# A change to a kernel

A Trainium2 kernel in raw Bass. Each change is traced through the code before it is run; then its result is given, and at the end why.

## The inputs

The reference program's inputs, by name, type and shape:

~~~text
x: float32 [8, 256, 1024]
condB_codebook: float32 [8]
itok_B_0_15: int32 [8]
L0_cond_weight: float32 [1024, 1024]
L0_cond_scale_log: float32 [1024, 8, 1]
L0_cond_lora_A: float32 [64, 1024]
L0_cond_lora_B: float32 [1024, 64]
L1_cond_W: float32 [1024, 1024]
L1_cond_lora_A: float32 [16, 1024, 16]
L1_cond_lora_B: float32 [16, 16, 1024]
~~~

## The kernel

This version passes the check below.

~~~python
import concourse.bass as bass
from concourse import mybir
from contextlib import ExitStack
P = 128
def two_layers(nc, xT, codebook, adapter, weightT, scale_log, lora0_a, lora0_bT, w1, lora1_a, lora1_b, out):
    f32, f32r, i32, u8 = mybir.dt.float32, mybir.dt.float32r, mybir.dt.int32, mybir.dt.uint8
    ALU, ACT, AX = mybir.AluOpType, mybir.ActivationFunctionType, mybir.AxisListType
    NB = xT.shape[0]
    D = w1.shape[0]
    DT = D // P
    TOK = xT.shape[2] // DT
    TT = TOK // P
    NA, _, _, R1 = lora1_a.shape
    R0 = lora0_bT.shape[0]
    G = scale_log.shape[1] // DT
    HB = D // 2
    QI = 2
    QC = QI * P
    OP = 2
    NQ = DT // QI
    NJ = DT // OP
    STEPS = NQ * NJ
    SE = OP * QC
    NL = codebook.shape[1]
    assert 2 * R0 == P and NB * R1 == P and 8 * R1 == P and OP * QC == 512 and NL == 8 and G == DT
    ctx = ExitStack()
    def sem(name):
        return ctx.enter_context(nc.semaphore(name))
    def sb(stack, name, shape, dt):
        return stack.enter_context(nc.sbuf_tensor(name, shape, dt))
    with ctx:
        NS = DT + 3
        early = ExitStack()
        stage = sb(early, "stage", [P, NS, D], f32)
        early.close()
        m_hi = sb(ctx, "m_hi", [P, DT, D], f32r)
        m_lo = sb(ctx, "m_lo", [P, DT, D], f32r)
        u_hi = sb(ctx, "u_hi", [P, DT, NB * R1], f32r)
        u_lo = sb(ctx, "u_lo", [P, DT, NB * R1], f32r)
        one = ExitStack()
        a0_hi = sb(one, "a0_hi", [P, D], f32r)
        a0_lo = sb(one, "a0_lo", [P, D], f32r)
        b0_hl = sb(one, "b0_hl", [P, D], f32r)
        delta = sb(one, "delta", [P, 3, SE], f32)
        wraw = sb(one, "wraw", [P, 2, OP, QC], f32)
        norm = sb(one, "norm", [P, 3, SE], f32)
        quan = sb(one, "quan", [P, 3, SE], f32)
        upper = sb(one, "upper", [P, SE], f32)
        mask = sb(one, "mask", [P, 2, NL - 1, SE], u8)
        a1_hi = sb(one, "a1_hi", [P, DT, NB * R1], f32r)
        a1_lo = sb(one, "a1_lo", [P, DT, NB * R1], f32r)
        ident = sb(one, "ident", [P, P], f32)
        ident_r = sb(one, "ident_r", [P, P], f32r)
        cbn = sb(one, "cbn", [P, NL], f32)
        cbt = sb(one, "cbt", [P, NL], f32)
        cbmax = sb(one, "cbmax", [P, 2], f32)
        thr = sb(one, "thr", [P, NL - 1], f32)
        brk = sb(one, "brk", [P, NL - 1], f32)
        negbrk = sb(one, "negbrk", [P, NL - 1], f32)
        scale = sb(one, "scale", [P, DT * G], f32)
        rscale = sb(one, "rscale", [P, DT * G], f32)
        ex = sb(one, "ex", [P, 3, DT * G], f32)
        ki = sb(one, "ki", [P, 2, DT * G], i32)
        kb = sb(one, "kb", [P, 2, DT * G], i32)
        weff_hi = sb(one, "weff_hi", [P, 2, OP, QC], f32r)
        weff_lo = sb(one, "weff_lo", [P, 2, OP, QC], f32r)
        ut = sb(one, "ut", [P, QC], f32)
        w_hi = sb(one, "w_hi", [P, DT, D], f32r)
        w_lo = sb(one, "w_lo", [P, DT, D], f32r)
        one.close()
        x_raw = sb(ctx, "x_raw", [P, 2, DT * TOK], f32)
        b_raw = sb(ctx, "b_raw", [P, D], f32)
        x_hi = sb(ctx, "x_hi", [P, 2, DT, TOK], f32r)
        x_lo = sb(ctx, "x_lo", [P, 2, DT, TOK], f32r)
        b_hl = sb(ctx, "b_hl", [P, 2, D], f32r)
        u_st = sb(ctx, "u_st", [P, 2, DT, 4, 2, R1], f32r)
        p_hl = sb(ctx, "p_hl", [P, 2, TOK], f32r)
        y = sb(ctx, "y", [P, 2, D], f32)
        acc = [ctx.enter_context(nc.psum_tensor(f"acc{i}", [P, HB], f32)) for i in range(4)]
        ps_u = ctx.enter_context(nc.psum_tensor("ps_u", [P, HB], f32))
        ps_t = ctx.enter_context(nc.psum_tensor("ps_t", [P, HB], f32))
        ps_d = [ctx.enter_context(nc.psum_tensor(f"ps_d{i}", [P, OP, QC], f32)) for i in range(2)]
        codebook_in = sem("codebook_in")
        scale_log_in = sem("scale_log_in")
        staged_in = [sem(f"staged_in{i}") for i in range(NS)]
        weight_in = [sem(f"weight_in{i}") for i in range(2)]
        x_in = [sem(f"x_in{i}") for i in range(2)]
        b_in = sem("b_in")
        y_out = [sem(f"y_out{i}") for i in range(2)]
        ident_made = sem("ident_made")
        brk_ready = sem("brk_ready")
        scale_ready = sem("scale_ready")
        diag_added = sem("diag_added")
        hi_made = sem("hi_made")
        lo_made_v = sem("lo_made_v")
        lo_made_g = sem("lo_made_g")
        vchain = sem("vchain")
        gchain = sem("gchain")
        delta_mm = sem("delta_mm")
        delta_sb = sem("delta_sb")
        wsum = sem("wsum")
        norm_ready = sem("norm_ready")
        mask_ready = sem("mask_ready")
        select_done = sem("select_done")
        weff_ready = sem("weff_ready")
        weff_hi_ready = sem("weff_hi_ready")
        weff_lo_ready = sem("weff_lo_ready")
        weff_used = sem("weff_used")
        m_acc = sem("m_acc")
        m_hi_ready = sem("m_hi_ready")
        m_lo_ready = sem("m_lo_ready")
        ut_mm = sem("ut_mm")
        ut_sb = sem("ut_sb")
        u_back = sem("u_back")
        u_hi_ready = sem("u_hi_ready")
        u_lo_ready = sem("u_lo_ready")
        x_hi_ready = sem("x_hi_ready")
        x_lo_ready = sem("x_lo_ready")
        b_hi_ready = sem("b_hi_ready")
        b_lo_ready = sem("b_lo_ready")
        u_st_ready = sem("u_st_ready")
        p_mm = sem("p_mm")
        p_hi_ready = sem("p_hi_ready")
        p_lo_ready = sem("p_lo_ready")
        y_mm = sem("y_mm")
        y_act = sem("y_act")
        y_dve = sem("y_dve")
        block = ctx.enter_context(nc.Block())
        W = [("w", t) for t in range(DT)]
        STAGED = ["b0", "a0"] + W[:3] + ["a1"] + W[3:]
        BY_POOL = ["b0", "a0"] + W[:3]
        BY_VECTOR = ["a1"] + W[3:]
        AT = {item: n for n, item in enumerate(STAGED)}
        MASK_ORDER = [0, 4, 1, 5, 2, 6, 3]
        def stage_wait(eng, item):
            eng.wait_ge(staged_in[AT[item]], 16 * {"b0": 2, "a0": 2, "a1": NB}.get(item, 1))
        def high_wait(eng, item):
            eng.wait_ge(hi_made, AT[item] + 1)
        def low_wait(eng, item):
            if item in BY_POOL:
                eng.wait_ge(lo_made_g, BY_POOL.index(item) + 1)
            else:
                eng.wait_ge(lo_made_v, BY_VECTOR.index(item) + 1)
        @block.sync
        def _(sp):
            def load(item):
                s, done = stage[:, AT[item], :], staged_in[AT[item]]
                if item in ("b0", "a0"):
                    src = {"b0": lora0_bT, "a0": lora0_a}[item]
                    sp.dma_start(s[0:R0, :], src).then_inc(done, 16)
                    sp.dma_start(s[R0:P, :], src).then_inc(done, 16)
                elif item == "a1":
                    s4 = s.rearrange("p (t b r) -> p t b r", t=DT, b=NB)
                    for b in range(NB):
                        e = sp.value_load(adapter[0:1, b:b + 1], min_val=0, max_val=NA - 1)
                        sp.dma_start(s4[:, :, b, :], lora1_a[bass.ds(e, 1), :, :, :].rearrange(
                            "a p t r -> (a p) t r")).then_inc(done, 16)
                else:
                    sp.dma_start(s, w1[item[1] * P:(item[1] + 1) * P, :]).then_inc(done, 16)
            def load_weight(k):
                q, j = k // NJ, k % NJ
                if k >= 2:
                    sp.wait_ge(wsum, k - 1)
                sp.dma_start(wraw[:, k % 2, :, :], weightT[j, :, :, q * QC:(q + 1) * QC]
                             ).then_inc(weight_in[k % 2], 16)
            sp.dma_start(ex[:, 0, :], scale_log).then_inc(scale_log_in, 16)
            load("b0")
            load("a0")
            sp.dma_start(cbt[:], codebook).then_inc(codebook_in, 16)
            load_weight(0)
            load(("w", 0))
            load(("w", 1))
            load_weight(1)
            load("a1")
            for t in range(2, DT):
                load(("w", t))
            for k in range(2, STEPS):
                load_weight(k)
            def load_x(b, slot):
                sp.dma_start(x_raw[:, slot, :], xT[bass.ds(b, 1), :, :].rearrange(
                    "b p c -> (b p) c")).then_inc(x_in[slot], 16)
            def load_b(b):
                e = sp.value_load(adapter[0:1, bass.ds(b, 1)], min_val=0, max_val=NA - 1)
                src = lora1_b[bass.ds(e, 1), :, :].rearrange("a r n -> (a r) n")
                for g in range(P // R1):
                    sp.dma_start(b_raw[g * R1:(g + 1) * R1, :], src).then_inc(b_in, 16)
            def store(b, tt, done):
                sp.wait_ge(y_act, done)
                sp.wait_ge(y_dve, done)
                sp.dma_start(out[bass.ds(b * TT + tt, 1), :, :].rearrange("t p n -> (t p) n"),
                             y[:, tt, :]).then_inc(y_out[tt], 16)
            sp.wait_ge(delta_mm, STEPS)
            sp.wait_ge(weff_ready, STEPS)
            load_x(0, 0)
            sp.wait_ge(weff_lo_ready, STEPS)
            sp.wait_ge(weff_hi_ready, STEPS)
            load_x(1, 1)
            load_b(0)
            for b in range(NB):
                if b + 1 < NB:
                    sp.wait_ge(b_hi_ready, b + 1)
                    sp.wait_ge(b_lo_ready, b + 1)
                    load_b(b + 1)
                if b + 2 < NB:
                    sp.wait_ge(x_hi_ready, b + 1)
                    sp.wait_ge(x_lo_ready, b + 1)
                    load_x(b + 2, b % 2)
                for tt in range(TT):
                    store(b, tt, b * TT + tt + 1)
            for tt in range(TT):
                sp.wait_ge(y_out[tt], 16 * NB)
        @block.gpsimd
        def _(pool):
            g = nc.gpsimd
            chain = [0]
            def link(ins):
                chain[0] += 1
                ins.then_inc(gchain, 1)
                pool.wait_ge(gchain, chain[0])
            link(g.memset(ident[:], 0.0))
            g.affine_select(out=ident[:], in_=ident[:], compare_op=ALU.not_equal, fill=1.0, base=0,
                            pattern=[[-1, P]], channel_multiplier=1).then_inc(ident_made, 1)
            pool.wait_ge(ident_made, 1)
            def diag(t):
                stage_wait(pool, ("w", t))
                d = stage[:, AT[("w", t)], t * P:(t + 1) * P]
                g.tensor_tensor(d, d, ident[:], ALU.add).then_inc(diag_added, 1)
            def low(item, dst, hi, rows=slice(0, P)):
                high_wait(pool, item)
                g.tensor_tensor(dst, stage[rows, AT[item], :], hi.bitcast(f32), ALU.subtract).then_inc(lo_made_g, 1)
            low("b0", b0_hl[R0:P, :], b0_hl[R0:P, :], slice(R0, P))
            low_wait(pool, "b0")
            diag(0)
            low("a0", a0_lo[:], a0_hi[:])
            diag(1)
            diag(2)
            for t in range(3):
                low(("w", t), w_lo[:, t, :], w_hi[:, t, :])
            for t in range(3, DT):
                diag(t)
            def sc(k):
                q, j = k // NJ, k % NJ
                s = scale[:].rearrange("p (t g) -> p t g", g=G)[:, j * OP:(j + 1) * OP, q * QI:(q + 1) * QI]
                return s.unsqueeze(3).broadcast_to([P, OP, QI, P])
            def dequantise(k):
                v = quan[:, k % 3, :]
                v4 = v.rearrange("p (t g c) -> p t g c", t=OP, g=QI)
                pool.wait_ge(select_done, 9 * (k + 1))
                link(g.tensor_tensor(v, v, norm[:, k % 3, :], ALU.subtract))
                link(g.tensor_tensor(v, v, norm[:, k % 3, :], ALU.add))
                link(g.tensor_tensor(v4, v4, sc(k), ALU.mult))
                pool.wait_ge(delta_sb, k + 1)
                g.tensor_tensor(v, v, delta[:, k % 3, :], ALU.add).then_inc(weff_ready, 1)
            def low_weff(k):
                pool.wait_ge(weff_hi_ready, k + 1)
                if k >= 2:
                    pool.wait_ge(weff_used, k - 1)
                g.tensor_tensor(weff_lo[:, k % 2, :, :].rearrange("p t c -> p (t c)"), quan[:, k % 3, :],
                                weff_hi[:, k % 2, :, :].rearrange("p t c -> p (t c)").bitcast(f32),
                                ALU.subtract).then_inc(weff_lo_ready, 1)
            pool.wait_ge(scale_ready, 1)
            for k in range(STEPS):
                if k:
                    low_weff(k - 1)
                dequantise(k)
            low_weff(STEPS - 1)
        @block.scalar
        def _(act):
            a = nc.scalar
            def high(item, dst):
                n = AT[item]
                stage_wait(act, item)
                if item[0] == "w":
                    act.wait_ge(diag_added, item[1] + 1)
                a.activation(dst, stage[:, n, :], ACT.Copy).then_inc(hi_made, 1)
            def copy_delta(k):
                act.wait_ge(delta_mm, k + 1)
                if k >= 3:
                    act.wait_ge(weff_ready, k - 2)
                a.activation(delta[:, k % 3, :], ps_d[k % 2][:].rearrange("p t c -> p (t c)"), ACT.Copy,
                             scale=0.5).then_inc(delta_sb, 1)
            def masks(k):
                act.wait_ge(norm_ready, k + 1)
                if k >= 2:
                    act.wait_ge(select_done, 9 * (k - 1))
                for i in MASK_ORDER:
                    a.activation(mask[:, k % 2, i, :], norm[:, k % 3, :], ACT.Sign,
                                 bias=negbrk[:, i:i + 1]).then_inc(mask_ready, 1)
            def high_weff(k):
                act.wait_ge(weff_ready, k + 1)
                if k >= 2:
                    act.wait_ge(weff_used, k - 1)
                    act.wait_ge(weff_lo_ready, k - 1)
                a.activation(weff_hi[:, k % 2, :, :].rearrange("p t c -> p (t c)"), quan[:, k % 3, :],
                             ACT.Copy).then_inc(weff_hi_ready, 1)
            def high_m(q):
                for i in range(QI):
                    for h in range(2):
                        act.wait_ge(m_acc, 4 * q + 2 * i + h + 1)
                        a.activation(m_hi[:, q * QI + i, h * HB:(h + 1) * HB], acc[2 * i + h][:],
                                     ACT.Copy).then_inc(m_hi_ready, 1)
            def take_ut(q):
                act.wait_ge(ut_mm, q + 1)
                if q:
                    act.wait_ge(u_back, q)
                a.activation(ut[:], ps_u[:, 0:QC], ACT.Copy).then_inc(ut_sb, 1)
            def high_u(q):
                act.wait_ge(u_back, q + 1)
                a.activation(u_hi[:, q * QI:(q + 1) * QI, :],
                             ps_t[:, 0:QC].rearrange("p (t c) -> p t c", t=QI), ACT.Copy).then_inc(u_hi_ready, 1)
            high("b0", b0_hl[:])
            high("a0", a0_hi[:])
            act.wait_ge(ident_made, 1)
            a.activation(ident_r[:], ident[:], ACT.Copy).then_inc(ident_made, 1)
            high(("w", 0), w_hi[:, 0, :])
            high(("w", 1), w_hi[:, 1, :])
            copy_delta(0)
            high(("w", 2), w_hi[:, 2, :])
            act.wait_ge(brk_ready, 1)
            for k in range(STEPS + 2):
                if k + 1 < STEPS:
                    copy_delta(k + 1)
                if k < STEPS:
                    masks(k)
                if k == 0:
                    high("a1", a1_hi[:].rearrange("p t c -> p (t c)"))
                    high(("w", 3), w_hi[:, 3, :])
                if k == 1:
                    high(("w", 4), w_hi[:, 4, :])
                    high(("w", 5), w_hi[:, 5, :])
                if k == 2:
                    high(("w", 6), w_hi[:, 6, :])
                    high(("w", 7), w_hi[:, 7, :])
                if k >= 2:
                    high_weff(k - 2)
                if k >= 2 + NJ and (k - 2) % NJ == 0:
                    high_m((k - 2) // NJ - 1)
                    take_ut((k - 2) // NJ - 1)
                if k >= 3 + NJ and (k - 3) % NJ == 0:
                    high_u((k - 3) // NJ - 1)
            def high_x(b):
                act.wait_ge(x_in[b % 2], 16 * (b // 2 + 1))
                if b >= 2:
                    act.wait_ge(y_mm, 2 * TT * (b - 1))
                a.activation(x_hi[:, b % 2, :, :].rearrange("p t c -> p (t c)"), x_raw[:, b % 2, :],
                             ACT.Copy).then_inc(x_hi_ready, 1)
            def high_b(b):
                act.wait_ge(b_in, 16 * (P // R1) * (b + 1))
                if b >= 2:
                    act.wait_ge(y_mm, 2 * TT * (b - 1))
                a.activation(b_hl[:, b % 2, :], b_raw[:], ACT.Copy).then_inc(b_hi_ready, 1)
            def stack_u(b):
                if b >= 2:
                    act.wait_ge(p_mm, b - 1)
                for c, u in enumerate((u_hi, u_lo)):
                    src = u[:, :, b * R1:(b + 1) * R1].bitcast(f32).unsqueeze(2).broadcast_to([P, DT, 4, R1])
                    a.activation(u_st[:, b % 2, :, :, c, :], src, ACT.Copy).then_inc(u_st_ready, 1)
            act.wait_ge(weff_lo_ready, STEPS)
            high_x(0)
            high_m(NQ - 1)
            take_ut(NQ - 1)
            high_u(NQ - 1)
            act.wait_ge(u_hi_ready, NQ)
            act.wait_ge(u_lo_ready, NQ)
            stack_u(0)
            high_b(0)
            for b in range(NB):
                if b + 1 < NB:
                    high_x(b + 1)
                    stack_u(b + 1)
                act.wait_ge(p_mm, b + 1)
                if b >= 2:
                    act.wait_ge(y_mm, 2 * TT * (b - 1))
                a.activation(p_hl[:, b % 2, :], ps_u[:, 0:TOK], ACT.Copy).then_inc(p_hi_ready, 1)
                if b + 1 < NB:
                    high_b(b + 1)
                for tt in range(TT):
                    act.wait_ge(y_mm, 2 * (b * TT + tt) + 1)
                    if b:
                        act.wait_ge(y_out[tt], 16 * b)
                    a.activation(y[:, tt, 0:HB], acc[2 * tt][:], ACT.Copy).then_inc(y_act, 1)
        @block.vector
        def _(dve):
            v = nc.vector
            chain = [0]
            def link(ins):
                chain[0] += 1
                ins.then_inc(vchain, 1)
                dve.wait_ge(vchain, chain[0])
            def low(item, dst, hi):
                high_wait(dve, item)
                v.tensor_tensor(dst, stage[:, AT[item], :], hi.bitcast(f32), ALU.subtract).then_inc(lo_made_v, 1)
            x_, r_, p_ = ex[:, 0, :], ex[:, 1, :], ex[:, 2, :]
            dve.wait_ge(scale_log_in, 16)
            link(v.tensor_scalar(x_, x_, -104.0, 89.5, ALU.max, ALU.min))
            link(v.tensor_scalar(ki[:, 1, :], x_, 1.4426950408889634, None, ALU.mult))
            link(v.tensor_copy(p_, ki[:, 1, :]))
            link(v.scalar_tensor_tensor(out=r_, in0=p_, scalar=-0.693359375, in1=x_, op0=ALU.mult, op1=ALU.add))
            link(v.scalar_tensor_tensor(out=r_, in0=p_, scalar=2.12194440e-4, in1=r_, op0=ALU.mult, op1=ALU.add))
            link(v.tensor_scalar(p_, r_, 1.0 / 5040, None, ALU.mult))
            for c in (1.0 / 720, 1.0 / 120, 1.0 / 24, 1.0 / 6, 0.5, 1.0):
                link(v.scalar_tensor_tensor(out=p_, in0=p_, scalar=c, in1=r_, op0=ALU.add, op1=ALU.mult))
            link(v.tensor_scalar(p_, p_, 1.0, None, ALU.add))
            link(v.tensor_scalar(ki[:, 0, :], ki[:, 1, :], 1, None, ALU.arith_shift_right))
            link(v.tensor_tensor(ki[:, 1, :], ki[:, 1, :], ki[:, 0, :], ALU.subtract))
            link(v.tensor_scalar(kb[:], ki[:], 127.0, None, ALU.add))
            link(v.tensor_scalar(kb[:], kb[:], 23, None, ALU.logical_shift_left))
            link(v.tensor_tensor(p_, p_, kb[:, 0, :].bitcast(f32), ALU.mult))
            link(v.tensor_tensor(scale[:], p_, kb[:, 1, :].bitcast(f32), ALU.mult))
            v.reciprocal(rscale[:], scale[:]).then_inc(scale_ready, 1)
            dve.wait_ge(scale_ready, 1)
            dve.wait_ge(codebook_in, 16)
            link(v.tensor_scalar(cbn[:], cbt[:], -1.0, None, ALU.mult))
            link(v.tensor_tensor(cbn[:], cbn[:], cbt[:], ALU.max))
            link(v.reduce_max(cbmax[:, 0:1], cbn[:], AX.X))
            link(v.tensor_scalar(cbmax[:, 0:1], cbmax[:, 0:1], 1e-8, None, ALU.max))
            link(v.reciprocal(cbmax[:, 1:2], cbmax[:, 0:1]))
            link(v.tensor_scalar(cbn[:], cbt[:], cbmax[:, 1:2], None, ALU.mult))
            link(v.tensor_tensor(thr[:], cbn[:, 0:NL - 1], cbn[:, 1:NL], ALU.add))
            link(v.tensor_scalar(thr[:], thr[:], 0.5, None, ALU.mult))
            link(v.tensor_copy(brk[:, 3:4], thr[:, 3:4]))
            link(v.tensor_tensor(brk[:, 1:2], thr[:, 1:2], brk[:, 3:4], ALU.min))
            link(v.tensor_tensor(brk[:, 5:6], thr[:, 5:6], brk[:, 3:4], ALU.max))
            link(v.tensor_tensor(brk[:, 2:5:2], thr[:, 2:5:2], brk[:, 1:4:2], ALU.max))
            link(v.tensor_tensor(brk[:, 2:5:2], brk[:, 2:5:2], brk[:, 3:6:2], ALU.min))
            link(v.tensor_tensor(brk[:, 0:1], thr[:, 0:1], brk[:, 1:2], ALU.min))
            link(v.tensor_tensor(brk[:, 6:7], thr[:, 6:7], brk[:, 5:6], ALU.max))
            v.tensor_scalar(negbrk[:], brk[:], -1.0, None, ALU.mult).then_inc(brk_ready, 1)
            def normalise(k):
                q, j = k // NJ, k % NJ
                dve.wait_ge(delta_sb, k + 1)
                dve.wait_ge(weight_in[k % 2], 16 * (k // 2 + 1))
                if k >= 3:
                    dve.wait_ge(weff_ready, k - 2)
                n = norm[:, k % 3, :]
                v.tensor_tensor(n, delta[:, k % 3, :], wraw[:, k % 2, :, :].rearrange("p t c -> p (t c)"),
                                ALU.add).then_inc(wsum, 1)
                dve.wait_ge(wsum, k + 1)
                n4 = n.rearrange("p (t g c) -> p t g c", t=OP, g=QI)
                r = rscale[:].rearrange("p (t g) -> p t g", g=G)[:, j * OP:(j + 1) * OP, q * QI:(q + 1) * QI]
                v.tensor_tensor(n4, n4, r.unsqueeze(3).broadcast_to([P, OP, QI, P]),
                                ALU.mult).then_inc(norm_ready, 1)
            def select(k):
                lower = quan[:, k % 3, :]
                if k >= 3:
                    dve.wait_ge(weff_lo_ready, k - 2)
                    dve.wait_ge(weff_hi_ready, k - 2)
                done = 9 * k
                if k:
                    dve.wait_ge(select_done, done)
                v.tensor_copy(lower, cbn[:, 0:1].broadcast_to([P, SE])).then_inc(select_done, 1)
                v.tensor_copy(upper[:], cbn[:, 4:5].broadcast_to([P, SE])).then_inc(select_done, 1)
                done += 2
                for n, i in enumerate(MASK_ORDER):
                    dve.wait_ge(mask_ready, 7 * k + n + 1)
                    dve.wait_ge(select_done, done + n - 1 + (i == 3))
                    dst = upper[:] if i > 3 else lower
                    data = upper[:] if i == 3 else cbn[:, i + 1:i + 2].broadcast_to([P, SE])
                    v.copy_predicated(dst, mask[:, k % 2, i, :], data).then_inc(select_done, 1)
            def low_m(q):
                for i in range(QI):
                    for h in range(2):
                        n = 4 * q + 2 * i + h + 1
                        dve.wait_ge(m_hi_ready, n)
                        s = slice(h * HB, (h + 1) * HB)
                        v.tensor_tensor(m_lo[:, q * QI + i, s], acc[2 * i + h][:],
                                        m_hi[:, q * QI + i, s].bitcast(f32), ALU.subtract).then_inc(m_lo_ready, 1)
            def low_u(q):
                dve.wait_ge(u_hi_ready, q + 1)
                v.tensor_tensor(u_lo[:, q * QI:(q + 1) * QI, :],
                                ps_t[:, 0:QC].rearrange("p (t c) -> p t c", t=QI),
                                u_hi[:, q * QI:(q + 1) * QI, :].bitcast(f32), ALU.subtract).then_inc(u_lo_ready, 1)
            def low_w(t):
                low(("w", t), w_lo[:, t, :], w_hi[:, t, :])
            normalise(0)
            for k in range(STEPS + 1):
                if k + 1 < STEPS:
                    normalise(k + 1)
                if k < STEPS:
                    select(k)
                if k == 0:
                    low("a1", a1_lo[:].rearrange("p t c -> p (t c)"), a1_hi[:].rearrange("p t c -> p (t c)"))
                    low_w(3)
                if k == 1:
                    low_w(4)
                    low_w(5)
                if k == 2:
                    low_w(6)
                    low_w(7)
                if k >= 1 + NJ and (k - 1) % NJ == 0 and k < STEPS:
                    low_m((k - 1) // NJ - 1)
                if k >= 2 + NJ and (k - 2) % NJ == 0:
                    low_u((k - 2) // NJ - 1)
            def low_x(b):
                dve.wait_ge(x_hi_ready, b + 1)
                v.tensor_tensor(x_lo[:, b % 2, :, :].rearrange("p t c -> p (t c)"), x_raw[:, b % 2, :],
                                x_hi[:, b % 2, :, :].rearrange("p t c -> p (t c)").bitcast(f32),
                                ALU.subtract).then_inc(x_lo_ready, 1)
            def low_b(b):
                dve.wait_ge(b_hi_ready, b + 1)
                v.tensor_tensor(b_hl[P // 2:P, b % 2, :], b_raw[P // 2:P, :],
                                b_hl[P // 2:P, b % 2, :].bitcast(f32), ALU.subtract).then_inc(b_lo_ready, 1)
            low_x(0)
            low_m(NQ - 1)
            low_u(NQ - 1)
            low_b(0)
            for b in range(NB):
                if b + 1 < NB:
                    low_x(b + 1)
                dve.wait_ge(p_hi_ready, b + 1)
                for g in (1, 3):
                    s = slice(32 * g, 32 * g + 32)
                    v.tensor_tensor(p_hl[s, b % 2, :], ps_u[s, 0:TOK], p_hl[s, b % 2, :].bitcast(f32),
                                    ALU.subtract).then_inc(p_lo_ready, 1)
                if b + 1 < NB:
                    low_b(b + 1)
                for tt in range(TT):
                    dve.wait_ge(y_mm, 2 * (b * TT + tt) + 2)
                    if b:
                        dve.wait_ge(y_out[tt], 16 * b)
                    v.tensor_copy(y[:, tt, HB:D], acc[2 * tt + 1][:]).then_inc(y_dve, 1)
        @block.tensor
        def _(pe):
            t_ = nc.tensor
            def delta_product(k):
                q, j = k // NJ, k % NJ
                if k >= 2:
                    pe.wait_ge(delta_sb, k - 1)
                for t in range(OP):
                    rows = b0_hl[:, (j * OP + t) * P:(j * OP + t + 1) * P]
                    for n, a0 in enumerate((a0_hi, a0_lo)):
                        last = t_.matmul(ps_d[k % 2][:, t, :], rows, a0[:, q * QC:(q + 1) * QC],
                                         start=(n == 0), stop=(n == 1))
                last.then_inc(delta_mm, 1)
            def w_ready(t):
                high_wait(pe, ("w", t))
                low_wait(pe, ("w", t))
            def accumulate(k):
                q, j = k // NJ, k % NJ
                first, last_step = j == 0, j == NJ - 1
                pe.wait_ge(weff_hi_ready, k + 1)
                pe.wait_ge(weff_lo_ready, k + 1)
                if q == 0:
                    for t in range(OP):
                        w_ready(j * OP + t)
                for i in range(QI):
                    for h in range(2):
                        if first and q:
                            pe.wait_ge(m_hi_ready, 4 * (q - 1) + 2 * i + h + 1)
                            pe.wait_ge(m_lo_ready, 4 * (q - 1) + 2 * i + h + 1)
                        bank, cols = acc[2 * i + h][:], slice(h * HB, (h + 1) * HB)
                        for t in range(OP):
                            o = j * OP + t
                            hi = weff_hi[:, k % 2, t, i * P:(i + 1) * P]
                            lo = weff_lo[:, k % 2, t, i * P:(i + 1) * P]
                            t_.matmul(bank, hi, w_hi[:, o, cols], start=first and t == 0, stop=False)
                            t_.matmul(bank, hi, w_lo[:, o, cols], start=False, stop=False)
                            t_.matmul(bank, lo, w_hi[:, o, cols], start=False, stop=False)
                        if last_step:
                            t_.matmul(bank, ident_r[:], w_hi[:, q * QI + i, cols], start=False, stop=False)
                            t_.matmul(bank, ident_r[:], w_lo[:, q * QI + i, cols], start=False,
                                      stop=True).then_inc(m_acc, 1)
                if k == 0:
                    low_wait(pe, "a1")
                if first and q:
                    pe.wait_ge(ut_sb, q)
                for t in range(OP):
                    o = j * OP + t
                    hi, lo = weff_hi[:, k % 2, t, :], weff_lo[:, k % 2, t, :]
                    t_.matmul(ps_u[:, 0:QC], a1_hi[:, o, :], hi, start=first and t == 0, stop=False)
                    t_.matmul(ps_u[:, 0:QC], a1_lo[:, o, :], hi, start=False, stop=False)
                    last = t_.matmul(ps_u[:, 0:QC], a1_hi[:, o, :], lo, start=False, stop=False)
                last.then_inc(weff_used, 1)
                if last_step:
                    for i in range(QI):
                        for n, a1 in enumerate((a1_hi, a1_lo)):
                            last = t_.matmul(ps_u[:, i * P:(i + 1) * P], a1[:, q * QI + i, :], ident_r[:],
                                             start=False, stop=(i == QI - 1 and n == 1))
                    last.then_inc(ut_mm, 1)
            def turn_u(q):
                pe.wait_ge(ut_sb, q + 1)
                if q:
                    pe.wait_ge(u_lo_ready, q)
                for i in range(QI):
                    last = t_.transpose(ps_t[:, i * P:(i + 1) * P], ut[:, i * P:(i + 1) * P], ident[:])
                last.then_inc(u_back, 1)
            high_wait(pe, "a0")
            low_wait(pe, "a0")
            delta_product(0)
            delta_product(1)
            delta_product(2)
            delta_product(3)
            pe.wait_ge(ident_made, 2)
            for k in range(STEPS):
                if k + 4 < STEPS:
                    delta_product(k + 4)
                accumulate(k)
                if k >= NJ and k % NJ == 0:
                    turn_u(k // NJ - 1)
            turn_u(NQ - 1)
            for b in range(NB):
                s = b % 2
                pe.wait_ge(x_hi_ready, b + 1)
                pe.wait_ge(x_lo_ready, b + 1)
                pe.wait_ge(u_st_ready, 2 * (b + 1))
                if b:
                    pe.wait_ge(p_lo_ready, 2 * b)
                    pe.wait_ge(p_hi_ready, b)
                for i in range(DT):
                    ust = u_st[:, s, i, :, :, :].rearrange("p a c r -> p (a c r)")
                    for n, xx in enumerate((x_hi, x_lo)):
                        last = t_.matmul(ps_u[:, 0:TOK], ust, xx[:, s, i, :], start=(i == 0 and n == 0),
                                         stop=(i == DT - 1 and n == 1))
                last.then_inc(p_mm, 1)
                for tt in range(TT):
                    tok = slice(tt * P, (tt + 1) * P)
                    for h in range(2):
                        bank, cols = acc[2 * tt + h][:], slice(h * HB, (h + 1) * HB)
                        if b:
                            pe.wait_ge(y_dve if h else y_act, TT * (b - 1) + tt + 1)
                        else:
                            pe.wait_ge(m_hi_ready, 4 * NQ)
                            pe.wait_ge(m_lo_ready, 4 * NQ)
                        for i in range(DT):
                            t_.matmul(bank, x_hi[:, s, i, tok], m_hi[:, i, cols], start=(i == 0), stop=False)
                            t_.matmul(bank, x_hi[:, s, i, tok], m_lo[:, i, cols], start=False, stop=False)
                            t_.matmul(bank, x_lo[:, s, i, tok], m_hi[:, i, cols], start=False, stop=False)
                        pe.wait_ge(p_lo_ready, 2 * (b + 1))
                        pe.wait_ge(b_lo_ready, b + 1)
                        t_.matmul(bank, p_hl[:, s, tok], b_hl[:, s, cols], start=False,
                                  stop=True).then_inc(y_mm, 1)
def kernel(x, condB_codebook, itok_B_0_15, L0_cond_weight, L0_cond_scale_log, L0_cond_lora_A,
           L0_cond_lora_B, L1_cond_W, L1_cond_lora_A, L1_cond_lora_B):
    import numpy as np
    import concourse.bacc as bacc
    from concourse import mybir
    from concourse.bass_utils import run_bass_kernel_spmd
    B, S, D = x.shape
    T = D // P
    NA, _, R = L1_cond_lora_A.shape
    laid = {
        "xT": np.asarray(x).reshape(B, S, T, P).transpose(0, 3, 2, 1).reshape(B, P, T * S),
        "codebook": np.tile(np.asarray(condB_codebook)[None, :], (P, 1)),
        "adapter": np.asarray(itok_B_0_15).reshape(1, B),
        "weight": np.asarray(L0_cond_weight).reshape(T // 2, 2, P, D).transpose(0, 2, 1, 3),
        "scale_log": np.asarray(L0_cond_scale_log).reshape(T, P, -1).transpose(1, 0, 2).reshape(P, -1),
        "lora0_a": np.asarray(L0_cond_lora_A),
        "lora0_bT": np.asarray(L0_cond_lora_B).T,
        "w1": np.asarray(L1_cond_W),
        "lora1_a": np.asarray(L1_cond_lora_A).reshape(NA, T, P, R).transpose(0, 2, 1, 3),
        "lora1_b": np.asarray(L1_cond_lora_B),
    }
    nc = bacc.Bacc("TRN2", target_bir_lowering=False, num_devices=1)
    arrays, args = {}, []
    for name, a in laid.items():
        a = np.ascontiguousarray(a)
        arrays[name] = a
        args.append(nc.dram_tensor(name, a.shape, mybir.dt.from_np(a.dtype), kind="ExternalInput").ap())
    args.append(nc.dram_tensor("y_out", (B * S // P, P, D), mybir.dt.float32, kind="ExternalOutput").ap())
    two_layers(nc, *args)
    r = run_bass_kernel_spmd(nc, [arrays], core_ids=[0])
    return r.results[0]["y_out"].reshape(B, S, D)
~~~

## The check

Each version is built for the chip and then run in the instruction-level simulator with its race detector on. The run must end, and the outputs must be finite and agree with the reference within bounds. A version can fail by a data race, a semaphore race, a deadlock, NaN or inf, wrong values, a read of memory that it has not written, or a refusal by the build. The simulator fills memory that was never written with NaN and refuses most reads of bytes that still belong to an earlier tile.

## Change 1, to the kernel above

~~~diff
--- before.py
+++ after.py
@@ -10,7 +10,7 @@
     DT = D // P
     TOK = xT.shape[2] // DT
     TT = TOK // P
-    NA, _, _, R1 = lora1_a.shape
+    NA, R1, _ = lora1_b.shape
     R0 = lora0_bT.shape[0]
     G = scale_log.shape[1] // DT
     HB = D // 2
@@ -128,10 +128,15 @@
         block = ctx.enter_context(nc.Block())
         W = [("w", t) for t in range(DT)]
         STAGED = ["b0", "a0"] + W[:3] + ["a1"] + W[3:]
-        BY_POOL = ["b0", "a0"] + W[:3]
-        BY_VECTOR = ["a1"] + W[3:]
+        BY_POOL = ["b0"] + W[:3]
+        BY_VECTOR = ["a0", "a1"] + W[3:]
         AT = {item: n for n, item in enumerate(STAGED)}
         MASK_ORDER = [0, 4, 1, 5, 2, 6, 3]
+        def staged(item):
+            s = stage[:, AT[item], :]
+            return s.rearrange("p (b t r) -> p t b r", b=NB, t=DT) if item == "a1" else s
+        def by_adapter(t):
+            return t[:].rearrange("p t (b r) -> p t b r", b=NB)
         def stage_wait(eng, item):
             eng.wait_ge(staged_in[AT[item]], 16 * {"b0": 2, "a0": 2, "a1": NB}.get(item, 1))
         def high_wait(eng, item):
@@ -150,11 +155,11 @@
                     sp.dma_start(s[0:R0, :], src).then_inc(done, 16)
                     sp.dma_start(s[R0:P, :], src).then_inc(done, 16)
                 elif item == "a1":
-                    s4 = s.rearrange("p (t b r) -> p t b r", t=DT, b=NB)
+                    s3 = s.rearrange("p (b c) -> p b c", b=NB)
                     for b in range(NB):
                         e = sp.value_load(adapter[0:1, b:b + 1], min_val=0, max_val=NA - 1)
-                        sp.dma_start(s4[:, :, b, :], lora1_a[bass.ds(e, 1), :, :, :].rearrange(
-                            "a p t r -> (a p) t r")).then_inc(done, 16)
+                        sp.dma_start(s3[:, b, :], lora1_a[bass.ds(e, 1), :, :].rearrange("a p c -> (a p) c")
+                                     ).then_inc(done, 16)
                 else:
                     sp.dma_start(s, w1[item[1] * P:(item[1] + 1) * P, :]).then_inc(done, 16)
             def load_weight(k):
@@ -164,15 +169,15 @@
                 sp.dma_start(wraw[:, k % 2, :, :], weightT[j, :, :, q * QC:(q + 1) * QC]
                              ).then_inc(weight_in[k % 2], 16)
             sp.dma_start(ex[:, 0, :], scale_log).then_inc(scale_log_in, 16)
+            sp.dma_start(cbt[:], codebook).then_inc(codebook_in, 16)
             load("b0")
             load("a0")
-            sp.dma_start(cbt[:], codebook).then_inc(codebook_in, 16)
             load_weight(0)
-            load(("w", 0))
-            load(("w", 1))
             load_weight(1)
+            for t in range(3):
+                load(("w", t))
             load("a1")
-            for t in range(2, DT):
+            for t in range(3, DT):
                 load(("w", t))
             for k in range(2, STEPS):
                 load_weight(k)
@@ -231,7 +236,6 @@
             low("b0", b0_hl[R0:P, :], b0_hl[R0:P, :], slice(R0, P))
             low_wait(pool, "b0")
             diag(0)
-            low("a0", a0_lo[:], a0_hi[:])
             diag(1)
             diag(2)
             for t in range(3):
@@ -242,15 +246,6 @@
                 q, j = k // NJ, k % NJ
                 s = scale[:].rearrange("p (t g) -> p t g", g=G)[:, j * OP:(j + 1) * OP, q * QI:(q + 1) * QI]
                 return s.unsqueeze(3).broadcast_to([P, OP, QI, P])
-            def dequantise(k):
-                v = quan[:, k % 3, :]
-                v4 = v.rearrange("p (t g c) -> p t g c", t=OP, g=QI)
-                pool.wait_ge(select_done, 9 * (k + 1))
-                link(g.tensor_tensor(v, v, norm[:, k % 3, :], ALU.subtract))
-                link(g.tensor_tensor(v, v, norm[:, k % 3, :], ALU.add))
-                link(g.tensor_tensor(v4, v4, sc(k), ALU.mult))
-                pool.wait_ge(delta_sb, k + 1)
-                g.tensor_tensor(v, v, delta[:, k % 3, :], ALU.add).then_inc(weff_ready, 1)
             def low_weff(k):
                 pool.wait_ge(weff_hi_ready, k + 1)
                 if k >= 2:
@@ -258,21 +253,29 @@
                 g.tensor_tensor(weff_lo[:, k % 2, :, :].rearrange("p t c -> p (t c)"), quan[:, k % 3, :],
                                 weff_hi[:, k % 2, :, :].rearrange("p t c -> p (t c)").bitcast(f32),
                                 ALU.subtract).then_inc(weff_lo_ready, 1)
+            def dequantise(k):
+                v = quan[:, k % 3, :]
+                v4 = v.rearrange("p (t g c) -> p t g c", t=OP, g=QI)
+                pool.wait_ge(select_done, 9 * (k + 1))
+                link(g.tensor_tensor(v, v, norm[:, k % 3, :], ALU.subtract))
+                link(g.tensor_tensor(v, v, norm[:, k % 3, :], ALU.add))
+                if k:
+                    low_weff(k - 1)
+                link(g.tensor_tensor(v4, v4, sc(k), ALU.mult))
+                pool.wait_ge(delta_sb, k + 1)
+                g.tensor_tensor(v, v, delta[:, k % 3, :], ALU.add).then_inc(weff_ready, 1)
             pool.wait_ge(scale_ready, 1)
             for k in range(STEPS):
-                if k:
-                    low_weff(k - 1)
                 dequantise(k)
             low_weff(STEPS - 1)
         @block.scalar
         def _(act):
             a = nc.scalar
             def high(item, dst):
-                n = AT[item]
                 stage_wait(act, item)
                 if item[0] == "w":
                     act.wait_ge(diag_added, item[1] + 1)
-                a.activation(dst, stage[:, n, :], ACT.Copy).then_inc(hi_made, 1)
+                a.activation(dst, staged(item), ACT.Copy).then_inc(hi_made, 1)
             def copy_delta(k):
                 act.wait_ge(delta_mm, k + 1)
                 if k >= 3:
@@ -322,8 +325,10 @@
                     copy_delta(k + 1)
                 if k < STEPS:
                     masks(k)
+                if k >= 2:
+                    high_weff(k - 2)
                 if k == 0:
-                    high("a1", a1_hi[:].rearrange("p t c -> p (t c)"))
+                    high("a1", by_adapter(a1_hi))
                     high(("w", 3), w_hi[:, 3, :])
                 if k == 1:
                     high(("w", 4), w_hi[:, 4, :])
@@ -331,8 +336,6 @@
                 if k == 2:
                     high(("w", 6), w_hi[:, 6, :])
                     high(("w", 7), w_hi[:, 7, :])
-                if k >= 2:
-                    high_weff(k - 2)
                 if k >= 2 + NJ and (k - 2) % NJ == 0:
                     high_m((k - 2) // NJ - 1)
                     take_ut((k - 2) // NJ - 1)
@@ -383,49 +386,58 @@
         def _(dve):
             v = nc.vector
             chain = [0]
-            def link(ins):
+            def low(item, dst, hi):
+                high_wait(dve, item)
+                v.tensor_tensor(dst, staged(item), hi.bitcast(f32), ALU.subtract).then_inc(lo_made_v, 1)
+            def turn(ins):
                 chain[0] += 1
                 ins.then_inc(vchain, 1)
-                dve.wait_ge(vchain, chain[0])
-            def low(item, dst, hi):
-                high_wait(dve, item)
-                v.tensor_tensor(dst, stage[:, AT[item], :], hi.bitcast(f32), ALU.subtract).then_inc(lo_made_v, 1)
+                if chain[0] > 1:
+                    dve.wait_ge(vchain, chain[0] - 1)
             x_, r_, p_ = ex[:, 0, :], ex[:, 1, :], ex[:, 2, :]
+            def horner(c):
+                return v.scalar_tensor_tensor(out=p_, in0=p_, scalar=c, in1=r_, op0=ALU.add, op1=ALU.mult)
             dve.wait_ge(scale_log_in, 16)
-            link(v.tensor_scalar(x_, x_, -104.0, 89.5, ALU.max, ALU.min))
-            link(v.tensor_scalar(ki[:, 1, :], x_, 1.4426950408889634, None, ALU.mult))
-            link(v.tensor_copy(p_, ki[:, 1, :]))
-            link(v.scalar_tensor_tensor(out=r_, in0=p_, scalar=-0.693359375, in1=x_, op0=ALU.mult, op1=ALU.add))
-            link(v.scalar_tensor_tensor(out=r_, in0=p_, scalar=2.12194440e-4, in1=r_, op0=ALU.mult, op1=ALU.add))
-            link(v.tensor_scalar(p_, r_, 1.0 / 5040, None, ALU.mult))
-            for c in (1.0 / 720, 1.0 / 120, 1.0 / 24, 1.0 / 6, 0.5, 1.0):
-                link(v.scalar_tensor_tensor(out=p_, in0=p_, scalar=c, in1=r_, op0=ALU.add, op1=ALU.mult))
-            link(v.tensor_scalar(p_, p_, 1.0, None, ALU.add))
-            link(v.tensor_scalar(ki[:, 0, :], ki[:, 1, :], 1, None, ALU.arith_shift_right))
-            link(v.tensor_tensor(ki[:, 1, :], ki[:, 1, :], ki[:, 0, :], ALU.subtract))
-            link(v.tensor_scalar(kb[:], ki[:], 127.0, None, ALU.add))
-            link(v.tensor_scalar(kb[:], kb[:], 23, None, ALU.logical_shift_left))
-            link(v.tensor_tensor(p_, p_, kb[:, 0, :].bitcast(f32), ALU.mult))
-            link(v.tensor_tensor(scale[:], p_, kb[:, 1, :].bitcast(f32), ALU.mult))
+            dve.wait_ge(codebook_in, 16)
+            turn(v.tensor_scalar(x_, x_, -104.0, 89.5, ALU.max, ALU.min))
+            turn(v.tensor_scalar(cbn[:], cbt[:], -1.0, None, ALU.mult))
+            turn(v.tensor_scalar(ki[:, 1, :], x_, 1.4426950408889634, None, ALU.mult))
+            turn(v.tensor_tensor(cbn[:], cbn[:], cbt[:], ALU.max))
+            turn(v.tensor_copy(p_, ki[:, 1, :]))
+            turn(v.reduce_max(cbmax[:, 0:1], cbn[:], AX.X))
+            turn(v.scalar_tensor_tensor(out=r_, in0=p_, scalar=-0.693359375, in1=x_, op0=ALU.mult, op1=ALU.add))
+            turn(v.tensor_scalar(cbmax[:, 0:1], cbmax[:, 0:1], 1e-8, None, ALU.max))
+            turn(v.scalar_tensor_tensor(out=r_, in0=p_, scalar=2.12194440e-4, in1=r_, op0=ALU.mult, op1=ALU.add))
+            turn(v.reciprocal(cbmax[:, 1:2], cbmax[:, 0:1]))
+            turn(v.tensor_scalar(p_, r_, 1.0 / 5040, None, ALU.mult))
+            turn(v.tensor_scalar(cbn[:], cbt[:], cbmax[:, 1:2], None, ALU.mult))
+            turn(horner(1.0 / 720))
+            turn(v.tensor_tensor(thr[:], cbn[:, 0:NL - 1], cbn[:, 1:NL], ALU.add))
+            turn(horner(1.0 / 120))
+            turn(v.tensor_scalar(thr[:], thr[:], 0.5, None, ALU.mult))
+            turn(horner(1.0 / 24))
+            turn(v.tensor_copy(brk[:, 3:4], thr[:, 3:4]))
+            turn(horner(1.0 / 6))
+            turn(v.tensor_tensor(brk[:, 1:2], thr[:, 1:2], brk[:, 3:4], ALU.min))
+            turn(horner(0.5))
+            turn(v.tensor_tensor(brk[:, 5:6], thr[:, 5:6], brk[:, 3:4], ALU.max))
+            turn(horner(1.0))
+            turn(v.tensor_scalar(ki[:, 0, :], ki[:, 1, :], 1, None, ALU.arith_shift_right))
+            turn(v.tensor_scalar(p_, p_, 1.0, None, ALU.add))
+            turn(v.tensor_tensor(ki[:, 1, :], ki[:, 1, :], ki[:, 0, :], ALU.subtract))
+            turn(v.tensor_tensor(brk[:, 2:5:2], thr[:, 2:5:2], brk[:, 1:4:2], ALU.max))
+            turn(v.tensor_scalar(kb[:], ki[:], 127.0, None, ALU.add))
+            turn(v.tensor_tensor(brk[:, 2:5:2], brk[:, 2:5:2], brk[:, 3:6:2], ALU.min))
+            turn(v.tensor_scalar(kb[:], kb[:], 23, None, ALU.logical_shift_left))
+            turn(v.tensor_tensor(brk[:, 0:1], thr[:, 0:1], brk[:, 1:2], ALU.min))
+            turn(v.tensor_tensor(p_, p_, kb[:, 0, :].bitcast(f32), ALU.mult))
+            turn(v.tensor_tensor(brk[:, 6:7], thr[:, 6:7], brk[:, 5:6], ALU.max))
+            turn(v.tensor_tensor(scale[:], p_, kb[:, 1, :].bitcast(f32), ALU.mult))
+            v.tensor_scalar(negbrk[:], brk[:], -1.0, None, ALU.mult).then_inc(brk_ready, 1)
+            dve.wait_ge(vchain, chain[0])
             v.reciprocal(rscale[:], scale[:]).then_inc(scale_ready, 1)
+            low("a0", a0_lo[:], a0_hi[:])
             dve.wait_ge(scale_ready, 1)
-            dve.wait_ge(codebook_in, 16)
-            link(v.tensor_scalar(cbn[:], cbt[:], -1.0, None, ALU.mult))
-            link(v.tensor_tensor(cbn[:], cbn[:], cbt[:], ALU.max))
-            link(v.reduce_max(cbmax[:, 0:1], cbn[:], AX.X))
-            link(v.tensor_scalar(cbmax[:, 0:1], cbmax[:, 0:1], 1e-8, None, ALU.max))
-            link(v.reciprocal(cbmax[:, 1:2], cbmax[:, 0:1]))
-            link(v.tensor_scalar(cbn[:], cbt[:], cbmax[:, 1:2], None, ALU.mult))
-            link(v.tensor_tensor(thr[:], cbn[:, 0:NL - 1], cbn[:, 1:NL], ALU.add))
-            link(v.tensor_scalar(thr[:], thr[:], 0.5, None, ALU.mult))
-            link(v.tensor_copy(brk[:, 3:4], thr[:, 3:4]))
-            link(v.tensor_tensor(brk[:, 1:2], thr[:, 1:2], brk[:, 3:4], ALU.min))
-            link(v.tensor_tensor(brk[:, 5:6], thr[:, 5:6], brk[:, 3:4], ALU.max))
-            link(v.tensor_tensor(brk[:, 2:5:2], thr[:, 2:5:2], brk[:, 1:4:2], ALU.max))
-            link(v.tensor_tensor(brk[:, 2:5:2], brk[:, 2:5:2], brk[:, 3:6:2], ALU.min))
-            link(v.tensor_tensor(brk[:, 0:1], thr[:, 0:1], brk[:, 1:2], ALU.min))
-            link(v.tensor_tensor(brk[:, 6:7], thr[:, 6:7], brk[:, 5:6], ALU.max))
-            v.tensor_scalar(negbrk[:], brk[:], -1.0, None, ALU.mult).then_inc(brk_ready, 1)
             def normalise(k):
                 q, j = k // NJ, k % NJ
                 dve.wait_ge(delta_sb, k + 1)
@@ -479,7 +491,7 @@
                 if k < STEPS:
                     select(k)
                 if k == 0:
-                    low("a1", a1_lo[:].rearrange("p t c -> p (t c)"), a1_hi[:].rearrange("p t c -> p (t c)"))
+                    low("a1", by_adapter(a1_lo), by_adapter(a1_hi))
                     low_w(3)
                 if k == 1:
                     low_w(4)
@@ -586,6 +598,7 @@
                 last.then_inc(u_back, 1)
             high_wait(pe, "a0")
             low_wait(pe, "a0")
+            low_wait(pe, "b0")
             delta_product(0)
             delta_product(1)
             delta_product(2)
@@ -647,7 +660,7 @@
         "lora0_a": np.asarray(L0_cond_lora_A),
         "lora0_bT": np.asarray(L0_cond_lora_B).T,
         "w1": np.asarray(L1_cond_W),
-        "lora1_a": np.asarray(L1_cond_lora_A).reshape(NA, T, P, R).transpose(0, 2, 1, 3),
+        "lora1_a": np.asarray(L1_cond_lora_A).reshape(NA, T, P, R).transpose(0, 2, 1, 3).reshape(NA, P, T * R),
         "lora1_b": np.asarray(L1_cond_lora_B),
     }
     nc = bacc.Bacc("TRN2", target_bir_lowering=False, num_devices=1)
~~~

### Trace

1. Hunks in order.
- `NA, R1, _ = lora1_b.shape` replaces the read from `lora1_a`.
- `a0` moves from `BY_POOL` to the head of `BY_VECTOR`. New helpers are `staged` and `by_adapter`.
- The a1 DMAs go to `s3[:, b, :]`, and the loads on SP are reordered.
- Pool loses `low("a0")`. `low_weff(k-1)` moves inside `dequantise(k)`.
- ACT runs `high_weff(k-2)` before the `high` calls, and a1 is read through a 4-D view.
- Vector's `link` becomes `turn`, with two chains interleaved, and `low("a0")` is added.
- PE gains `low_wait(pe, "b0")`. The host flattens `lora1_a`.

2. Sizes. W runs to t=7, so DT=8 and D=1024. `NB*R1==P` and `8*R1==P` give R1=16, NB=8. `lora1_b` is [NA, R, N], so R1=16 still. NQ=NJ=4, STEPS=16, SE=512. No tensor's size changes, so the overlays keep their bytes.

3. The a1 layout. The host gives [NA, P, T*R] with columns (t r), 128 of them. `s3 = s.rearrange("p (b c) -> p b c", b=NB)` makes c=128, so shapes match. The stage row is then (b t r). `staged("a1")` uses `"p (b t r) -> p t b r"`, shape [128,8,8,16]. `by_adapter(a1_hi)` views `p t (b r)` as the same shape. Element (t,b,r) therefore lands at t*128+b*16+r, which is where `a1_hi[:, o, :]` reads it. Partition is dim 0 and three free dims remain, within the 4-D operand of the Trainium skill's SBUF page. `normalise` already gives Vector an operand whose three free dims cannot merge (steps G, 1, 0). All eight DMAs increment one semaphore and the only wait is for the full 16*8.

4. Counters. ACT issues `high` as b0, a0, w0, w1, w2, a1, w3..., matching `AT`, so `hi_made` thresholds hold. Pool lows run b0, w0, w1, w2, giving `lo_made_g` 1..4 as `BY_POOL` indexes. Vector lows run a0, a1, w3..w7, giving `lo_made_v` 1..7. Does PE lose the b0 low that Pool's order used to imply? The added `low_wait(pe, "b0")` restores it before `delta_product(0)`.

5. The interleaved Vector chain. `turn` number n waits for `vchain` n-1 after issue, so instruction n+1 may overlap n but not n-1. Every neighbouring pair must be disjoint. Numbering:
1 x_, 2 cbn, 3 ki1 (needs 1), 4 cbn (2), 5 p_ (3), 6 cbmax0 (4), 7 r_ (5), 8 cbmax0 (6), 9 r_ (7), 10 cbmax1 (8), 11 p_ (9), 12 cbn (10), 13 horner (11), 14 thr (12), 15 horner, 16 thr (14), 17 horner, 18 brk3 (16), 19 horner, 20 brk1 (18), 21 horner, 22 brk5 (18), 23 horner (21).
Each dependence is at a distance of two or more.

6. The tail breaks the strict alternation. 24 writes ki0 from ki1; 25 is p_ += 1 (needs 23, distance 2); 26 writes ki1 (24). 27 is brk 2,4 from brk 1,3 (20 and 18). 28 reads both ki halves (26, distance 2). 29 reads brk 2,4 (27) and brk 3,5 (22). 30 shifts kb (28). 31 is brk0. 32 is p_ times kb0 (30, 25). 33 is brk6 (22). 34 is scale (32). Pairs 23/24, 24/25, 25/26 and 26/27 touch disjoint bytes: p_ against ki, and ki against brk.
Overwrites of something still being read: 11 overwrites p_, last read by 9; 12 overwrites cbn, last read by 6; 26 overwrites ki1, read by 24. All have been waited for.
`negbrk` issues after `vchain` 33, so brk6 and brk0 have landed. `rscale` issues after `vchain` 34, so scale has landed, and `scale_ready` then also covers Pool's read of `scale`.

7. Can different increments meet a `vchain` wait? Both outstanding increments come from Vector, whose queue the Trainium skill's PSUM page calls strict FIFO, and they are attached to the instructions. The count n-1 is reached only once the first n-1 finish in order. `select` already relies on staged waits of this kind within one engine.

8. `low("a0")` on Vector: `high_wait` gives `hi_made` 2, so `a0_hi` is written, and stage a0 was ready for ACT. PE then waits `lo_made_v` 1. `x_raw` later covers `a0_hi` and `a0_lo`, but SP waits for `delta_mm` 16, which follows PE's wait. Could it block? Vector needs ACT's first two copies only; Pool reaches `low("b0")` after `hi_made` 1. PE starts, `copy_delta(0)` runs, and ACT goes on to w2, which Pool awaits. There is no cycle.

9. Pool's reorder. `low_weff(k-1)` now needs `select(k)`. First trip: k=0 has no low. At k=1 it runs after `select_done` 18, and `weff_hi_ready` 1 comes from ACT iteration 2. Before that, ACT iteration 2 needs `copy_delta(3)` with `weff_ready` 1 (dequantise(0)) and `masks(2)` with `norm_ready` 3 and `select_done` 9. Vector's `normalise(2)` precedes `select(1)`, so these come.
Middle: ACT iteration 6 holds `high_m(0)`, which needs accumulate(3), hence weff_lo(3), hence Pool in dequantise(4) after `select(4)`. Vector passes `select(4)` on `masks(4)` and `normalise(5)` with `weff_ready` 3. `high_weff(3)` is in ACT iteration 5 and `weff_used` 2 comes from accumulate(1). Vector waits in `low_m(0)` only after `select(5)`, and ACT's `masks(6)` needs `normalise(6)`, issued before that `select(5)`. It closes.
accumulate(4) needs weff_lo(4) from dequantise(5), after `select(5)`, and `m_lo_ready` from `low_m(0)`. Then turn_u(0) feeds ACT's `high_u(0)` at iteration 7, while Vector's `low_u(0)` comes after `normalise(7)` and `select(6)`. This also closes.
End: ACT iteration 17 issues `high_weff(15)`, and the trailing `low_weff(15)` needs `weff_used` 14 from accumulate(13), whose weff_lo came in dequantise(14).

10. Slots under that reorder. `low_weff(k-1)` reads quan slot (k-1)%3 while Pool's linked operations use k%3. `select(k+2)` overwrites the former only after `weff_lo_ready` k. weff_hi slot reuse still waits for `weff_lo_ready` k-1 and `weff_used`. The multiply follows a finished add, because `link` waited.

11. ACT's move matters only at k=2: `high_weff(0)` before w6 and w7. It needs dequantise(0), which needs `select(0)` and Pool's diag(3..7), which wait on DMA alone. Vector's wait for w6 comes after `select(2)`. No loop forms.

12. Overlays. `m_hi` over stage is written after `m_acc`, hence after PE's low waits for a0, b0, a1 and all w. `x_lo` slot 0 covers mask and the first 1024 bytes of `a1_hi` (o=0,1), last read at step 12. `high_x(0)` waits `weff_lo_ready` 16, which follows `weff_used` 14. SP's new order has no waits before its weight loads for k≥2, so nothing there can stall.

13. Weighing: no fault was found. The riskiest change is the `turn` overlap, especially 24 to 28. The wait for `chain[0] - 1` together with distances of at least two closes it, and `dve.wait_ge(vchain, chain[0])` closes the last link. The forecast is a pass, with some residual doubt over the 4-D a1 views.

Verdict before the run: it passes the check (chance of passing: 89 in 100).

### Result

The version passed the check.

## Why change 1 passed

A near version failed with a data race:

~~~text
RaceCondition: Single-core race (core 0)
READ(b0_hl) without proper synchronization with prior op WRITE(b0_hl) which is Pool instruction #8, but this READ is only synchronized with Pool instructions through #4.
Prior Instruction I-533 :  PL TensorTensor wait:S[hi_made]>=1 out=[dt.float32r@b0_hl_set+65536:[[1024, 64], [1, 1024]]] in=[dt.float32@stage_set+720896:[[11264, 64], [1, 1024]], dt.float32@b0_hl_set+65536:[[1024, 64], [1, 1024]]] op=AluOpType.subtract  update:S[lo_made_g]++1
[cut]
~~~

From that version to this one:

~~~diff
--- before.py
+++ after.py
@@ -599,4 +599,5 @@
             high_wait(pe, "a0")
             low_wait(pe, "a0")
+            low_wait(pe, "b0")
             delta_product(0)
             delta_product(1)
~~~

The place that the near version breaks is the half of `b0_hl` from partition `R0` up. Pool writes it in `low("b0", b0_hl[R0:P, :], ...)`, and PE reads all its partitions through `rows` in `delta_product`.

In the kernel before the change both lows were Pool's: with `BY_POOL = ["b0", "a0"] + W[:3]`, `low_wait(pe, "a0")` meant `lo_made_g` 2, which Pool reaches only after the b0 low. The change moves a0 to Vector, so the same call now waits for `lo_made_v` 1, which says nothing about Pool. `high_wait(pe, "a0")` covers only ACT's copies. The added `low_wait(pe, "b0")`, that is `lo_made_g` 1, restores the order.

The near version differs by that line alone. Its message names the write: a Pool subtract into `b0_hl` over 64 partitions that updates `lo_made_g`, with the read synchronised only through Pool instruction #4, not #8. The text is cut before the reader, which is likely PE's first delta matmul.

The rule comes from the code and the message: a wait on one engine's counter does not by itself order another engine's write. The overview skill page agrees that engines synchronise only through semaphores.

On a chip. No chip run of this version is shown, and a pass in the simulator leaves that open.

The trace in hindsight. The forecast was right. Step 4 decided it: it asked whether PE loses the b0 low that Pool's order implied and closed on the added wait, exactly the line the near run tests. Recounted: 34 turns with every dependence at distance two or more, `lo_made_g` 1 to 4, `lo_made_v` 1 to 7, and 1024 bytes of `a1_hi` under `x_lo` slot 0. Step 13 ranked the `turn` overlap as riskiest, a judgement that the near run does not test. The pass settles, for this checker, the doubt over the 4-D a1 views and the deadlock question of step 9. No step rested on left-out lines.

To carry over. When a producer step moves to another engine and another counter, list which earlier writes of the old engine its wait also covered, and check that each reader of those writes has its own wait.
